# A change to a kernel

A Trainium2 kernel in raw Bass. Each change is traced through the code before it is run; then its result is given, and at the end why.

## The inputs

The reference program's inputs, by name, type and shape:

~~~text
L0_attn_x: float32 [1, 1024, 256]
L0_attn_wq: float32 [256, 256]
L0_attn_wk: float32 [256, 256]
L0_attn_wv: float32 [256, 256]
L0_attn_wo: float32 [256, 256]
L0_ffn_gate_weight: float32 [64, 256]
L0_ffn_w_gate: float32 [64, 256, 96]
L0_ffn_w_up: float32 [64, 256, 96]
L0_ffn_w_down: float32 [64, 96, 256]
~~~

## The kernel

This version passes the check below. Parts that the changes do not touch are left out, as marked.

~~~python
from contextlib import ExitStack
import concourse.bass as bass
from concourse import mybir
F32 = mybir.dt.float32
F32R = mybir.dt.float32r
BF16 = mybir.dt.bfloat16
I32 = mybir.dt.int32
U32 = mybir.dt.uint32
ALU = mybir.AluOpType
ACT = mybir.ActivationFunctionType
AX = mybir.AxisListType
P = 128
N = 1024
D = 256
NT = N // P
DC = D // P
H = 16
DK = D // H
HG = 4
G = H // HG
VW = 32
E = 64
K = 8
I = 96
ROW = D + 1 + 2 * K
TOK, EXP, WGT = D, D + 1, D + 1 + K
W_ROW = DC * 2 * I + D
MASKED = -1.0e30
TAKEN = -3.0e38
EPS = 1e-5
LN_FIRST = 2
PAIRS = N * K
U = 8
STEPS = (PAIRS // P + E) // U
MIN_STEPS = E // U
TILES = STEPS * U + U
NY = 4
BOUNDED = "the tables are made with first slots clamped to PAIRS and experts to E - 1"
A_BANKS = (6, 7)
STAGE_DMAS = 5
A_STEPS = ((0, 1), (2,), (3,), (4,), (5,), (6,), (7,), ())
def a_units(i):
    width = (i + 1) * P
    return [(0, width)] if width <= 512 else [(0, 512), (512, width - 512)]
def halves(kt):
    return [(max(kt * P, lo), lo + 512) for lo in (0, 512) if kt * P < lo + 512]
def wait_turn(eng, semaphore, value):
    if not isinstance(value, int) or value > 0:
        eng.wait_ge(semaphore, value)
def build(nc, x, cos, sin, w_in, w_out, w_exp, out):
    ctx = ExitStack()
    with ctx:
        def sb(name, shape, dt=F32):
            return ctx.enter_context(nc.sbuf_tensor(name, shape, dt))
        def sem(name):
            return ctx.enter_context(nc.semaphore(name))
        def dram(name, shape, dt=F32):
            return nc.dram_tensor(name, shape, dt).ap()
        WIN = 3 * D + E
        qk_parts = dram("qk_parts", [2, 2 * D, N])
# ... lines 61 to 70 left out
        ident_b = sb("ident_b", [P, P], BF16)
        ones_b = sb("ones_b", [P, P], BF16)
        before_b = sb("before_b", [P, P], BF16)
        mask_kq = sb("mask_kq", [P, P], BF16)
        mask_qk = sb("mask_qk", [P, 512], BF16)
# ... lines 76 to 88 left out
        v_aug = sb("v_aug", [P, NT, H, VW])
        qz = sb("qz", [P, 2, HG, N], F32R)
        kz = sb("kz", [P, 2, HG, N], F32R)
        mx = sb("mx", [P, 2, HG, NT])
        mx_low = sb("mx_low", [P, 2, HG, NT // 2])
        neg_hi = sb("neg_hi", [HG * NT, 2, P], F32R)
        neg_lo = sb("neg_lo", [HG * NT, 2, P], F32R)
        probs = sb("probs", [P, 2, HG, N])
        att_raw = sb("att_raw", [P, N])
# ... lines 98 to 104 left out
        chosen = sb("chosen", [P, NT, E], BF16)
# ... lines 106 to 109 left out
        slot_map = replaced
# ... lines 111 to 113 left out
        cnt = sb("cnt", [P, E])
# ... lines 115 to 131 left out
        def part_of(flat, n, width, rows_=P):
            return flat[0:rows_, n * width:(n + 1) * width]
# ... lines 134 to 150 left out
        ps = ctx.enter_context(nc.psum_tensor("ps", [P, 8, 512], F32))
        s_x = [sem(f"x_loaded{t}") for t in range(NT)]
        s_w = sem("weights_loaded")
        s_const = sem("constants_ready")
# ... lines 155 to 157 left out
        s_clear = sem("spare_rows_set")
# ... lines 159 to 167 left out
        s_rope = sem("rope_products")
# ... lines 169 to 172 left out
        s_parts = [sem(f"parts_stored{b}") for b in range(2)]
        s_staged = [sem(f"heads_staged{b}") for b in range(2)]
        s_ap = sem("a_unit_made")
        s_ad = sem("a_unit_used")
        s_mx = sem("maxima_ready")
        s_neg = sem("negmax_ready")
        s_negd = [sem(f"negmax_placed{b}") for b in range(2)]
        s_bp = sem("scores_made")
        s_be = sem("probs_ready")
        s_pv = sem("pv_done")
        s_acc = sem("att_out")
# ... lines 184 to 218 left out
        CONSTS = 8
        a_order = []
        for g in range(-1, G + 1):
            for kt in range(NT):
                if kt == 2 and g >= 1:
                    a_order += [("post", g - 1, q) for q in range(2)]
                if g + 1 < G and g < G:
                    a_order += [("max", g + 1, i, j, u)
                                for j in range(HG) for i in A_STEPS[kt] for u in range(len(a_units(i)))]
            if g + 1 < G:
                a_order.append(("neg", g + 1))
        a_no = {key: n for n, key in enumerate(a_order)}
        def b_no(g, kt, j):
            return (g * NT + kt) * HG + j
        def sum_buf(j):
            return probs[:, j // 2, 2 * (j % 2):2 * (j % 2) + 2, :].rearrange("p a (t d) -> p (a t) d", d=D)
        block = ctx.enter_context(nc.Block())
        @block.sync
        def _(sp):
# ... lines 238 to 241 left out
            for b in range(2):
                for tile, lo, hi, src in ((qz, 64, P, zero), (kz, 64, 96, zero), (kz, 96, 98, ones), (kz, 98, P, zero)):
                    sp.dma_start(tile[lo:hi, b].bitcast(F32).rearrange("p h (a n) -> p (h a) n", n=P),
# ... lines 245 to 251 left out
            for t in range(NT):
                for w, (tile, ready) in enumerate(((part_hi, s_hi), (part_lo, s_lo))):
                    sp.wait_ge(ready, t + 1)
                    sp.dma_start(qk_parts[w].rearrange("(b p) n -> p b n", p=P)[:, :, t * P:(t + 1) * P],
                                 tile[:, t % 2, :].bitcast(F32).rearrange("p (b n) -> p b n", n=P),
                                 ).then_inc(s_parts[t % 2], 16)
            def stage(g):
                if g >= 2:
                    sp.wait_ge(s_bp, b_no(g - 2, NT - 1, HG - 1) + 1)
                for j in range(HG):
                    f = (g * HG + j) * DK
                    q, k = qk_parts[:, f:f + DK, :], qk_parts[:, D + f:D + f + DK, :]
                    qd, kd = qz[:, g % 2, j, :].bitcast(F32), kz[:, g % 2, j, :].bitcast(F32)
                    for dst_rows, src in ((qd[0:32], q), (qd[32:64], q), (kd[0:32], k),
                                          (kd[32:48], k[1]), (kd[48:64], k[0])):
                        sp.dma_start(dst_rows, src).then_inc(s_staged[g % 2], 16)
            def place_negmax(g):
                sp.wait_ge(s_neg, g + 1)
                if g < 2:
                    sp.wait_ge(s_clear, 16 * 8)
                for r, src in ((96, neg_hi), (97, neg_lo)):
                    sp.dma_start(qz[r:r + 1, g % 2, :, :].bitcast(F32).rearrange("o h (i q) -> o (h i) q", q=P),
                                 src[:, g % 2, :].bitcast(F32)).then_inc(s_negd[g % 2], 16)
            for b in range(2):
                sp.wait_ge(s_parts[b], 16 * NT)
            stage(0)
            stage(1)
            place_negmax(0)
            for g in range(1, G):
                place_negmax(g)
                if g + 1 < G:
                    stage(g + 1)
# ... lines 284 to 323 left out
        def _(pool):
            chained = [0]
            def link(ins):
                chained[0] += 1
                ins.then_inc(s_pchain, 1)
                pool.wait_ge(s_pchain, chained[0])
# ... lines 330 to 339 left out
            pool.affine_select(out=ident_b[:, :], in_=ident_b[:, :], compare_op=ALU.not_equal, fill=1.0, base=0,
                               pattern=[[-1, P]], channel_multiplier=1).then_inc(s_const, 1)
            pool.memset(ones_b[:, :], 1.0).then_inc(s_const, 1)
            link(pool.memset(before_b[:, :], 1.0))
            pool.affine_select(out=before_b[:, :], in_=before_b[:, :], compare_op=ALU.is_gt, fill=0.0, base=0,
# ... lines 345 to 377 left out
            def step(s):
                for u in range(1, U + 1):
                    add(s * U + u, u % NY, s * (U // NY) + u // NY)
# ... lines 381 to 395 left out
        def _(act):
# ... lines 397 to 400 left out
            def xT_out(t):
                act.wait_ge(s_xT, t + 1)
                act.activation(xnT[:, :, t * P:(t + 1) * P],
                               ps[:, t % 2, 0:DC * P].rearrange("p (c n) -> p c n", n=P), ACT.Copy).then_inc(s_xTe, 1)
            def v_out(t):
                act.wait_ge(s_proj, t + 1)
                act.activation(v_aug[:, t, :, 0:DK], ps[:, 4 + t % 2, 0:D].rearrange("p (h c) -> p h c", c=DK), ACT.Copy)
                act.activation(logits[:, t, :], ps[:, 4 + t % 2, D:D + E], ACT.Copy).then_inc(s_vlog, 1)
            def hi_out(t):
                act.wait_ge(s_qkT, t + 1)
                if t >= 2:
                    act.wait_ge(s_parts[t % 2], 32 * (t // 2))
                act.activation(part_hi[:, t % 2, :], ps[:, 6 + t % 2, :], ACT.Copy).then_inc(s_hi, 1)
# ... lines 414 to 421 left out
            def exps(g, kt, j):
                n = b_no(g, kt, j)
                act.wait_ge(s_bp, n + 1)
                if kt * HG + j >= 2 * HG or g > 0:
                    act.wait_ge(s_pv, g * NT + kt - 1)
                act.activation(probs[:, kt % 2, j, kt * P:N],
                               ps[:, 2 * (n % 2):2 * (n % 2) + 2, :].rearrange("p a b -> p (a b)")[:, kt * P:N],
                               ACT.Exp, scale=DK ** -0.5).then_inc(s_be, 1)
            def att_out(g):
                act.wait_ge(s_pv, (g + 1) * NT)
                if g >= 1:
                    act.wait_ge(s_ap, a_no[("post", g - 1, 1)] + 1)
                act.activation(att_raw[:, :], ps[:, 4:6, :].rearrange("p a b -> p (a b)"), ACT.Copy).then_inc(s_acc, 1)
            for g in range(G):
                for kt in range(NT):
                    for j in range(HG):
                        exps(g, kt, j)
                    if g == 0 and kt == 0:
                        act.wait_ge(s_d, 1)
                        act.activation(top_e[:, :, :], top_d[:, :, :], ACT.Exp).then_inc(s_e, 1)
                    if g > 0 and kt == 0:
                        att_out(g - 1)
# ... lines 444 to 450 left out
            def tanh(n, b):
                act.wait_ge(s_gu, n + 1)
                wait_turn(act, s_h, n - 1)
                act.activation(th[b], ps[0:I, 2 + b, 0:P], ACT.Tanh, scale=0.5).then_inc(s_th, 1)
            def result(n, u, b, added):
                act.wait_ge(s_dn, n + 1)
                act.wait_ge(s_meta, n + 1)
                wait_turn(act, s_add[u], 16 * added)
                act.activation(y_sb[u], ps[:, 4 + b, 0:D], ACT.Copy, scale=w_slot[u][:, 0:1]).then_inc(s_y, 1)
# ... lines 460 to 471 left out
        def _(pe):
# ... lines 473 to 511 left out
            for t in range(NT):
                pe.matmul(ps[:, 4, 0:E], ones_b[:, :], chosen[:, t, :], start=(t == 0), stop=(t == NT - 1))
            for t in range(NT):
                for s in range(t + 1):
                    last = pe.matmul(ps[:, 5, t * E:(t + 1) * E], before_b[:, :] if s == t else ones_b[:, :],
                                     chosen[:, s, :], start=(s == 0), stop=(s == t))
            last.then_inc(s_cnt, 1)
            def a_free(key):
                n = a_no[key]
                if n >= 2:
                    pe.wait_ge(s_ad, n - 1)
                elif n == 0:
                    pe.wait_ge(s_lo, NT)
                return ps[:, A_BANKS[n % 2], :]
            def max_scores(g, i, j):
                for u, (lo, width) in enumerate(a_units(i)):
                    bank = a_free(("max", g, i, j, u))
                    pe.matmul(bank[:, 0:width], qz[0:96, g % 2, j, i * P:(i + 1) * P],
                              kz[0:96, g % 2, j, lo:lo + width], start=True, stop=True).then_inc(s_ap, 1)
            def neg_transpose(g):
                key = ("neg", g)
                bank = a_free(key)
                pe.wait_ge(s_mx, g + 1)
                pe.transpose(bank[0:HG * NT, 0:P], mx[:, g % 2, :, :].rearrange("p h i -> p (h i)"),
                             ident[:, :]).then_inc(s_ap, 1)
            def scores(g, kt, j):
                n = b_no(g, kt, j)
                if n >= 2:
                    pe.wait_ge(s_be, n - 1)
                else:
                    pe.wait_ge(s_rope, 3 * NT)
                two = ps[:, 2 * (n % 2):2 * (n % 2) + 2, :].rearrange("p a b -> p (a b)")
                for lo, hi in halves(kt):
                    diagonal = lo == kt * P
                    last = pe.matmul(two[:, lo:hi], kz[:, g % 2, j, kt * P:(kt + 1) * P], qz[:, g % 2, j, lo:hi],
                                     start=True, stop=True, skip_group_check=True)
                    if diagonal:
                        last = pe.matmul(two[:, lo:lo + P], ident_b[:, :], mask_kq[:, :], start=False, stop=True,
                                         skip_group_check=True)
                last.then_inc(s_bp, 1)
            def pv(g, kt):
                pe.wait_ge(s_be, b_no(g, kt, HG - 1) + 1)
                if kt == 0 and g >= 1:
                    pe.wait_ge(s_acc, g)
                for lo, hi in halves(kt):
                    for j in range(HG):
                        last = pe.matmul(ps[VW * j:VW * (j + 1), 4 + lo // 512, lo % 512:(hi - 1) % 512 + 1],
                                         v_aug[:, kt, g * HG + j, :], probs[:, kt % 2, j, lo:hi],
                                         start=(kt == 0), stop=True,
                                         skip_group_check=True)
                last.then_inc(s_pv, 1)
            def post(g, q):
                bank = a_free(("post", g, q))
                pe.wait_ge(s_acc, g + 1)
                for t in range(4):
                    last = pe.transpose(bank[:, t * P:(t + 1) * P], att_raw[:, (4 * q + t) * P:(4 * q + t + 1) * P],
                                        ident[:, :])
                last.then_inc(s_ap, 1)
            for g in range(-1, G + 1):
                for kt in range(NT):
                    if kt == 0 and 0 <= g < G:
                        pe.wait_ge(s_negd[g % 2], 32 * (g // 2 + 1))
                    if kt == 0 and g == -1:
                        pe.wait_ge(s_clear, 16 * 8)
                    if kt == 0 and g + 1 < G:
                        pe.wait_ge(s_staged[(g + 1) % 2], 16 * STAGE_DMAS * HG * ((g + 1) // 2 + 1))
                    if kt == 0 and g == 0:
                        pe.wait_ge(s_smap, 1)
                    if kt == 2 and g >= 1:
                        post(g - 1, 0)
                        post(g - 1, 1)
                    for j in range(HG):
                        if 0 <= g < G:
                            scores(g, kt, j)
                        if g + 1 < G:
                            for i in A_STEPS[kt]:
                                max_scores(g + 1, i, j)
                    if 0 <= g < G and kt >= 1:
                        pv(g, kt - 1)
                    if kt == 0 and g >= 1:
                        pv(g - 1, NT - 1)
                if g + 1 < G:
                    neg_transpose(g + 1)
# ... lines 595 to 633 left out
            def down(n, u, b):
                pe.wait_ge(s_h, n + 1)
                pe.matmul(ps[:, 4 + b, 0:D], hh[b], wdn[u], start=True, stop=True).then_inc(s_dn, 1)
# ... lines 637 to 653 left out
        def _(dve):
            chained = [0]
            def link(ins):
                chained[0] += 1
                ins.then_inc(s_vchain, 1)
                dve.wait_ge(s_vchain, chained[0])
# ... lines 660 to 664 left out
            def normalise(t):
                dve.wait_ge(s_rstd, 1 if t < LN_FIRST else 2)
                dve.tensor_scalar(rows[:, t, 0:D], x_sb[:, t, :], moments[:, t, 0:1], rstd[:, t:t + 1],
                                  ALU.subtract, ALU.mult).then_inc(s_xn, 1)
# ... lines 669 to 674 left out
                def table(tab):
                    return tab[:, t, :].rearrange("p (a c) -> p a c", a=1).to_broadcast([P, heads, DK])
# ... lines 677 to 715 left out
            def count_and_map():
                dve.wait_ge(s_cnt, 1)
                link(dve.tensor_copy(cnt[:, :], ps[:, 4, 0:E]))
                link(dve.tensor_tensor_scan(end_e[:, :], ones[:, 0:E], cnt[:, :], 0.0, ALU.mult, ALU.add))
                link(dve.tensor_tensor(base_e[:, :], end_e[:, :], cnt[:, :], ALU.subtract))
                link(dve.scalar_tensor_tensor(slot_map[:, :, :], ps[:, 5, :].rearrange("p (t e) -> p t e", e=E), 1.0,
                                              base_e[:, :].rearrange("p (a e) -> p a e", a=1)
                                              .to_broadcast([P, NT, E]), ALU.add, ALU.add))
                dve.sem_inc(s_smap, 1)
                link(dve.tensor_tensor(slot_map[:, :, :], slot_map[:, :, :], chosen[:, :, :], ALU.mult))
                for t in range(NT):
                    last = dve.max(slot_f[:, t, :], slot_map[:, t, :])
                link(last)
                dve.tensor_scalar(slot_i[:, :, :], slot_f[:, :, :], -1.0, None, ALU.add).then_inc(s_sloti, 1)
            def weights():
                dve.wait_ge(s_e, 1)
                link(dve.tensor_reduce(top_s[:, :], top_e[:, :, :], AX.X, ALU.add))
                link(dve.reciprocal(top_r[:, :], top_s[:, :]))
                dve.scalar_tensor_tensor(rows[:, :, WGT:WGT + K], top_e[:, :, :], 0.5,
                                         top_r[:, :].rearrange("p (t a) -> p t a", a=1).to_broadcast([P, NT, K]),
                                         ALU.mult, ALU.mult).then_inc(s_route, 1)
            def tile_columns():
                link(dve.tensor_scalar(n_i[:, 0, :], cnt[:, :], float(P - 1), None, ALU.add))
                link(dve.tensor_scalar(n_i[:, 1, :], n_i[:, 0, :], P.bit_length() - 1, None, ALU.arith_shift_right))
                link(dve.tensor_scalar(n_e[:, :], n_i[:, 1, :], 1.0, None, ALU.max))
                link(dve.tensor_tensor_scan(t_end[:, :], ones[:, 0:E], n_e[:, :], 0.0, ALU.mult, ALU.add))
                dve.tensor_scalar(steps_f[:, :], t_end[:, E - 1:E], -2.0, None, ALU.add)
                link(dve.tensor_tensor(t_beg[:, :], t_end[:, :], n_e[:, :], ALU.subtract))
                dve.tensor_scalar(steps_i[:, :], steps_f[:, :], U.bit_length() - 1, None, ALU.arith_shift_right)
                dve.scalar_tensor_tensor(shift_e[:, :], t_beg[:, :], -float(P), base_e[:, :], ALU.mult, ALU.add)
                dve.tensor_scalar(is_le[:, 0, :], t_beg[:, :], part[:, 0:1], None, ALU.is_le)
                link(dve.tensor_scalar(is_le[:, 1, :], t_end[:, :], part[:, 0:1], None, ALU.is_le))
                dve.tensor_reduce(col[:, 0:1], is_le[:, 1, :], AX.X, ALU.add)
                link(dve.tensor_tensor(hot[:, :], is_le[:, 0, :], is_le[:, 1, :], ALU.subtract))
                dve.tensor_tensor_reduce(junk_e[:, 0, :], hot[:, :], shift_e[:, :], 1.0, 0.0, ALU.mult, ALU.add,
                                         col[:, 1:2])
                link(dve.tensor_tensor_reduce(junk_e[:, 1, :], hot[:, :], end_e[:, :], 1.0, 0.0, ALU.mult, ALU.add,
                                              col[:, 2:3]))
                dve.tensor_scalar(col[:, 3:4], col[:, 0:1], float(E - 1), None, ALU.min)
                link(dve.scalar_tensor_tensor(col[:, 4:5], part[:, 0:1], float(P), col[:, 1:2], ALU.mult, ALU.add))
                link(dve.tensor_scalar(col[:, 4:5], col[:, 4:5], float(PAIRS), None, ALU.min))
                link(dve.tensor_tensor(col[:, 5:6], col[:, 2:3], col[:, 4:5], ALU.subtract))
                for a, c in enumerate((4, 3, 5)):
                    last = dve.tensor_scalar(spread[:, a, :], ident[:, :], col[:, c:c + 1], None, ALU.mult)
                last.then_inc(s_spread, 1)
            def tables():
                link(dve.memset(tile_row[:, 0::2], PAIRS))
                dve.memset(tile_row[:, 1::2], 0)
                dve.memset(tile_exp[:, :], 0.0)
                link(dve.tensor_copy(tile_out[:, :], part[:, 1:2].to_broadcast([P, TILES])))
                dve.wait_ge(s_spread2, 1)
                dve.tensor_copy(tile_row[0:1, 0:2 * P:2], ps[0:1, 4, 0:P])
                dve.tensor_copy(tile_row[0:1, 1:2 * P:2], ps[0:1, 4, P:2 * P])
                dve.tensor_copy(tile_exp[:, 0:P], ps[:, 4, P:2 * P])
                dve.tensor_scalar(tile_out[:, 0:P], ps[:, 4, 2 * P:3 * P], part[:, 0:1], part[:, 1:2],
                                  ALU.is_le, ALU.mult).then_inc(s_table, 1)
            def use_max(g, i, j):
                for u, (lo, width) in enumerate(a_units(i)):
                    n = a_no[("max", g, i, j, u)]
                    bank = ps[:, A_BANKS[n % 2], 0:width]
                    dve.wait_ge(s_ap, n + 1)
                    if lo + width == (i + 1) * P:
                        dve.tensor_tensor_reduce(bank, bank, mask_qk[:, 512 - width:512], 1.0, TAKEN,
                                                 ALU.add, ALU.max, mx[:, g % 2, j, i:i + 1]).then_inc(s_ad, 1)
                    else:
                        dve.reduce_max(mx_low[:, g % 2, j, i - 4:i - 3], bank, AX.X).then_inc(s_ad, 1)
            def use_neg(g):
                dve.wait_ge(s_ad, a_no[("neg", g)])
                dve.tensor_tensor(mx[:, g % 2, :, 4:8], mx[:, g % 2, :, 4:8], mx_low[:, g % 2, :, :],
                                  ALU.max).then_inc(s_mx, 1)
                n = a_no[("neg", g)]
                dve.wait_ge(s_ap, n + 1)
                bank = ps[0:HG * NT, A_BANKS[n % 2], 0:P]
                link(dve.tensor_scalar(neg_hi[:, g % 2, :], bank, -1.0, None, ALU.mult))
                dve.scalar_tensor_tensor(neg_lo[:, g % 2, :], bank, -1.0, neg_hi[:, g % 2, :].bitcast(F32),
                                         ALU.mult, ALU.subtract).then_inc(s_neg, 1)
                dve.wait_ge(s_neg, g + 1)
                dve.sem_inc(s_ad, 1)
            def use_post(g, q):
                n = a_no[("post", g, q)]
                dve.wait_ge(s_ap, n + 1)
                bank = ps[:, A_BANKS[n % 2], :].rearrange("p (t h c) -> p t h c", h=HG, c=VW)
                link(dve.reciprocal(rec[:, :, :].rearrange("p t (h a) -> p t h a", a=1), bank[:, :, :, DK:DK + 1]))
                dve.tensor_tensor(
                    att[:, 4 * q:4 * q + 4, g * HG * DK:(g + 1) * HG * DK].rearrange("p t (h c) -> p t h c", c=DK),
                    bank[:, :, :, 0:DK],
                    rec[:, :, :].rearrange("p t (h a) -> p t h a", a=1).to_broadcast([P, 4, HG, DK]),
                    ALU.mult).then_inc(s_att, 1)
                dve.wait_ge(s_att, 2 * g + q + 1)
                dve.sem_inc(s_ad, 1)
            for g in range(-1, G + 1):
                for kt in range(NT):
                    if kt == 2 and g >= 1:
                        use_post(g - 1, 0)
                        use_post(g - 1, 1)
                    for j in range(HG):
                        if g + 1 < G:
                            for i in A_STEPS[kt]:
                                use_max(g + 1, i, j)
                    if g == -1 and kt == 0:
                        count_and_map()
                    if g == 0 and kt == 0:
                        weights()
                    if g == 1 and kt == 0:
                        tile_columns()
                if g + 1 < G:
                    use_neg(g + 1)
# ... lines 823 to 835 left out
            def rows_out(n, b):
                dve.wait_ge(s_T, n + 1)
                wait_turn(dve, s_gu, n - 1)
                dve.tensor_copy(xgT[b], ps[:, b, 0:DC * P]).then_inc(s_Te, 1)
# ... lines 840 to 870 left out
def kernel(**inputs):
# ... lines 872 to 878 left out
    sin = np.repeat(np.sin(ang), 2, axis=1).astype(f32) * np.tile(np.array([-1, 1], f32), DK // 2)
    def by_tile(a):
        return np.ascontiguousarray(a.reshape(NT, P, DK).transpose(1, 0, 2))
# ... lines 882 to 893 left out
    args = [nc.dram_tensor(k, v.shape, mybir.dt.from_np(v.dtype), kind="ExternalInput").ap() for k, v in arrays.items()]
    out = nc.dram_tensor("out", (N, D), F32, kind="ExternalOutput").ap()
# ... lines 896 to 899 left out
~~~

## The check

Each version is built for the chip and then run in the instruction-level simulator with its race detector on. The run must end, and the outputs must be finite and agree with the reference within bounds. A version can fail by a data race, a semaphore race, a deadlock, NaN or inf, wrong values, a read of memory that it has not written, or a refusal by the build. The simulator fills memory that was never written with NaN and refuses most reads of bytes that still belong to an earlier tile.

## Change 1, to the kernel above

~~~diff
--- before.py
+++ after.py
@@ -36,14 +36,40 @@
 TILES = STEPS * U + U
 NY = 4
 BOUNDED = "the tables are made with first slots clamped to PAIRS and experts to E - 1"
-A_BANKS = (6, 7)
-STAGE_DMAS = 5
-A_STEPS = ((0, 1), (2,), (3,), (4,), (5,), (6,), (7,), ())
+B_BANKS, PV_BANK, A_BANKS = (0, 1, 2), 3, (5, 6, 7)
+HALF = N // 2
+CT = NT // 2
+A_START = 6
 def a_units(i):
     width = (i + 1) * P
     return [(0, width)] if width <= 512 else [(0, 512), (512, width - 512)]
 def halves(kt):
-    return [(max(kt * P, lo), lo + 512) for lo in (0, 512) if kt * P < lo + 512]
+    return [(max(kt * P, lo), lo + HALF) for lo in (0, HALF) if kt * P < lo + HALF]
+def attention_order():
+    jobs = [(i, j) for i in reversed(range(NT)) for j in range(HG)]
+    at = {}
+    for g in range(-1, G + 1):
+        left, taken, passed = list(jobs), 0, 0
+        work = HG * NT * (NT + 1) // 2
+        skipped = sum(n // HG + 1 for n in range(A_START))
+        for step in range(NT):
+            for j in range(HG):
+                here = at[(g, step, j)] = []
+                passed += step + 1
+                if step == 1 and j == 0 and g >= 0 and g < G:
+                    here.append(("neg", g, 0))
+                if step == 2 and j == 0 and g >= 1:
+                    here += [("post", g - 1, q) for q in range(2)]
+                if g + 1 >= G:
+                    continue
+                share = 1 if g < 0 else (passed - skipped) / (work - skipped - NT)
+                while left and taken < share * work:
+                    i, h = left.pop(0)
+                    taken += i + 1
+                    here += [("max", g + 1, i, h, u) for u in range(len(a_units(i)))]
+                    if (i, h) == ((CT, HG - 1) if g < 0 else (CT - 1, 2)):
+                        here.append(("neg", g + 1, 1))
+    return at
 def wait_turn(eng, semaphore, value):
     if not isinstance(value, int) or value > 0:
         eng.wait_ge(semaphore, value)
@@ -70,6 +96,7 @@
         ones = sb("ones", [P, P])
         ident_b = sb("ident_b", [P, P], BF16)
         ones_b = sb("ones_b", [P, P], BF16)
+        zero_b = sb("zero_b", [P, P], BF16)
         before_b = sb("before_b", [P, P], BF16)
         mask_kq = sb("mask_kq", [P, P], BF16)
         mask_qk = sb("mask_qk", [P, 512], BF16)
@@ -87,12 +114,12 @@
         part_hi = sb("part_hi", [P, 2, 4 * P], F32R)
         part_lo = sb("part_lo", [P, 2, 4 * P], F32R)
         v_aug = sb("v_aug", [P, NT, H, VW])
-        qz = sb("qz", [P, 2, HG, N], F32R)
-        kz = sb("kz", [P, 2, HG, N], F32R)
-        mx = sb("mx", [P, 2, HG, NT])
-        mx_low = sb("mx_low", [P, 2, HG, NT // 2])
-        neg_hi = sb("neg_hi", [HG * NT, 2, P], F32R)
-        neg_lo = sb("neg_lo", [HG * NT, 2, P], F32R)
+        qz = sb("qz", [P, 2, 2, HG, HALF], F32R)
+        kz = sb("kz", [P, 2, 2, HG, HALF], F32R)
+        mx = sb("mx", [P, 2, 2, HG, CT])
+        mx_low = sb("mx_low", [P, 2, HG, CT])
+        neg_hi = sb("neg_hi", [HG * CT, 2, 2, P], F32R)
+        neg_lo = sb("neg_lo", [HG * CT, 2, 2, P], F32R)
         probs = sb("probs", [P, 2, HG, N])
         att_raw = sb("att_raw", [P, N])
         rec = sb("rec", [P, 4, HG])
@@ -171,12 +198,13 @@
         s_hi = sem("hi_ready")
         s_lo = sem("lo_ready")
         s_parts = [sem(f"parts_stored{b}") for b in range(2)]
-        s_staged = [sem(f"heads_staged{b}") for b in range(2)]
+        s_sq = [[sem(f"q_staged{b}{c}") for c in range(2)] for b in range(2)]
+        s_sk = [[sem(f"k_staged{b}{c}") for c in range(2)] for b in range(2)]
         s_ap = sem("a_unit_made")
         s_ad = sem("a_unit_used")
         s_mx = sem("maxima_ready")
         s_neg = sem("negmax_ready")
-        s_negd = [sem(f"negmax_placed{b}") for b in range(2)]
+        s_negd = [[sem(f"negmax_placed{b}{c}") for c in range(2)] for b in range(2)]
         s_bp = sem("scores_made")
         s_be = sem("probs_ready")
         s_pv = sem("pv_done")
@@ -216,20 +244,20 @@
         s_all = sem("all_added")
         s_fin = [sem(f"final_sum{i}") for i in range(2)]
         s_out = sem("stored")
-        CONSTS = 8
-        a_order = []
-        for g in range(-1, G + 1):
-            for kt in range(NT):
-                if kt == 2 and g >= 1:
-                    a_order += [("post", g - 1, q) for q in range(2)]
-                if g + 1 < G and g < G:
-                    a_order += [("max", g + 1, i, j, u)
-                                for j in range(HG) for i in A_STEPS[kt] for u in range(len(a_units(i)))]
-            if g + 1 < G:
-                a_order.append(("neg", g + 1))
-        a_no = {key: n for n, key in enumerate(a_order)}
-        def b_no(g, kt, j):
-            return (g * NT + kt) * HG + j
+        CONSTS = 9
+        a_at = attention_order()
+        a_order = [unit for units in a_at.values() for unit in units]
+        a_no = {unit: n for n, unit in enumerate(a_order)}
+        def a_bank(unit):
+            return ps[:, A_BANKS[a_no[unit] % len(A_BANKS)], :]
+        b_order = [(g, kt, j, lo) for g in range(G) for kt in reversed(range(NT)) for j in range(HG)
+                   for lo, _ in halves(kt)]
+        b_numbers = {unit: n for n, unit in enumerate(b_order)}
+        def b_no(g, kt, j, lo=None):
+            return b_numbers[(g, kt, j, halves(kt)[-1][0] if lo is None else lo)]
+        def head_rows(tile, g, j, tile_no, rows_):
+            c, t = divmod(tile_no, CT)
+            return tile[0:rows_, g % 2, c, j, t * P:(t + 1) * P]
         def sum_buf(j):
             return probs[:, j // 2, 2 * (j % 2):2 * (j % 2) + 2, :].rearrange("p a (t d) -> p (a t) d", d=D)
         block = ctx.enter_context(nc.Block())
@@ -241,7 +269,7 @@
             sp.wait_ge(s_zero, 2)
             for b in range(2):
                 for tile, lo, hi, src in ((qz, 64, P, zero), (kz, 64, 96, zero), (kz, 96, 98, ones), (kz, 98, P, zero)):
-                    sp.dma_start(tile[lo:hi, b].bitcast(F32).rearrange("p h (a n) -> p (h a) n", n=P),
+                    sp.dma_start(tile[lo:hi, b].bitcast(F32).rearrange("p c h (a n) -> p (c h a) n", n=P),
                                  src[lo:hi, 0:P].rearrange("p (a n) -> p a n", a=1)
                                  .to_broadcast([hi - lo, HG * NT, P])).then_inc(s_clear, 16)
             for j in range(NY):
@@ -249,38 +277,58 @@
                     sp.dma_start(y_acc[j][r:r + 3 * P, :].rearrange("(p a) d -> p (a d)", a=3),
                                  zero[:, :]).then_inc(s_zeroed, 16)
             sp.dma_start(slots[PAIRS:PAIRS + P, :], zero[:, 0:ROW]).then_inc(s_zeroed, 16)
-            for t in range(NT):
+            def store_parts(t):
                 for w, (tile, ready) in enumerate(((part_hi, s_hi), (part_lo, s_lo))):
                     sp.wait_ge(ready, t + 1)
                     sp.dma_start(qk_parts[w].rearrange("(b p) n -> p b n", p=P)[:, :, t * P:(t + 1) * P],
                                  tile[:, t % 2, :].bitcast(F32).rearrange("p (b n) -> p b n", n=P),
                                  ).then_inc(s_parts[t % 2], 16)
-            def stage(g):
-                if g >= 2:
-                    sp.wait_ge(s_bp, b_no(g - 2, NT - 1, HG - 1) + 1)
-                for j in range(HG):
-                    f = (g * HG + j) * DK
-                    q, k = qk_parts[:, f:f + DK, :], qk_parts[:, D + f:D + f + DK, :]
-                    qd, kd = qz[:, g % 2, j, :].bitcast(F32), kz[:, g % 2, j, :].bitcast(F32)
-                    for dst_rows, src in ((qd[0:32], q), (qd[32:64], q), (kd[0:32], k),
-                                          (kd[32:48], k[1]), (kd[48:64], k[0])):
-                        sp.dma_start(dst_rows, src).then_inc(s_staged[g % 2], 16)
-            def place_negmax(g):
-                sp.wait_ge(s_neg, g + 1)
+            def stage_k(g, c):
+                f, n = D + g * HG * DK, slice(c * HALF, (c + 1) * HALF)
+                for r, w in ((0, 0), (16, 1), (32, 1), (48, 0)):
+                    sp.dma_start(kz[r:r + DK, g % 2, c, :, :].bitcast(F32),
+                                 qk_parts[w, f:f + HG * DK, n].rearrange("(j f) n -> f j n", j=HG),
+                                 ).then_inc(s_sk[g % 2][c], 16)
+            def stage_q(g, c):
+                f, n = g * HG * DK, slice(c * HALF, (c + 1) * HALF)
+                for r, w in ((0, 0), (16, 1), (32, 0), (48, 1)):
+                    sp.dma_start(qz[r:r + DK, g % 2, c, :, :].bitcast(F32),
+                                 qk_parts[w, f:f + HG * DK, n].rearrange("(j f) n -> f j n", j=HG),
+                                 ).then_inc(s_sq[g % 2][c], 16)
+            def place_negmax(g, c):
+                sp.wait_ge(s_neg, 2 * g + 2 - c)
                 if g < 2:
                     sp.wait_ge(s_clear, 16 * 8)
                 for r, src in ((96, neg_hi), (97, neg_lo)):
-                    sp.dma_start(qz[r:r + 1, g % 2, :, :].bitcast(F32).rearrange("o h (i q) -> o (h i) q", q=P),
-                                 src[:, g % 2, :].bitcast(F32)).then_inc(s_negd[g % 2], 16)
+                    sp.dma_start(qz[r:r + 1, g % 2, c, :, :].bitcast(F32).rearrange("o h (i q) -> o (h i) q", q=P),
+                                 src[:, g % 2, c, :].bitcast(F32)).then_inc(s_negd[g % 2][c], 16)
+            for t in range(NT):
+                store_parts(t)
+                if t == CT:
+                    for b in range(2):
+                        sp.wait_ge(s_parts[b], 16 * CT)
+                    stage_k(0, 0)
             for b in range(2):
                 sp.wait_ge(s_parts[b], 16 * NT)
-            stage(0)
-            stage(1)
-            place_negmax(0)
-            for g in range(1, G):
-                place_negmax(g)
-                if g + 1 < G:
-                    stage(g + 1)
+            stage_q(0, 1)
+            stage_k(0, 1)
+            stage_q(0, 0)
+            for c in (1, 0):
+                stage_k(1, c)
+                stage_q(1, c)
+            for c in (1, 0):
+                place_negmax(0, c)
+            for g in range(G - 1):
+                if g + 2 < G:
+                    sp.wait_ge(s_bp, b_no(g, CT, HG - 1) + 1)
+                    stage_k(g + 2, 1)
+                place_negmax(g + 1, 1)
+                if g + 2 < G:
+                    sp.wait_ge(s_bp, b_no(g, 0, HG - 1) + 1)
+                    stage_q(g + 2, 1)
+                    stage_k(g + 2, 0)
+                    stage_q(g + 2, 0)
+                place_negmax(g + 1, 0)
             sp.wait_ge(s_zeroed, 16 * (3 * NY + 1))
             sp.wait_ge(s_res, NT)
             sp.dma_start(y_acc[0][0:N, :].rearrange("(t p) d -> p t d", p=P), x_sb[:, :, :]).then_inc(s_resd, 16)
@@ -340,6 +388,7 @@
             pool.affine_select(out=ident_b[:, :], in_=ident_b[:, :], compare_op=ALU.not_equal, fill=1.0, base=0,
                                pattern=[[-1, P]], channel_multiplier=1).then_inc(s_const, 1)
             pool.memset(ones_b[:, :], 1.0).then_inc(s_const, 1)
+            pool.memset(zero_b[:, :], 0.0).then_inc(s_const, 1)
             link(pool.memset(before_b[:, :], 1.0))
             pool.affine_select(out=before_b[:, :], in_=before_b[:, :], compare_op=ALU.is_gt, fill=0.0, base=0,
                                pattern=[[1, P]], channel_multiplier=-1).then_inc(s_const, 1)
@@ -419,27 +468,30 @@
                 if t >= 1:
                     hi_out(t - 1)
             hi_out(NT - 1)
-            def exps(g, kt, j):
-                n = b_no(g, kt, j)
-                act.wait_ge(s_bp, n + 1)
-                if kt * HG + j >= 2 * HG or g > 0:
-                    act.wait_ge(s_pv, g * NT + kt - 1)
-                act.activation(probs[:, kt % 2, j, kt * P:N],
-                               ps[:, 2 * (n % 2):2 * (n % 2) + 2, :].rearrange("p a b -> p (a b)")[:, kt * P:N],
-                               ACT.Exp, scale=DK ** -0.5).then_inc(s_be, 1)
+            def exps(g, step, j):
+                kt = NT - 1 - step
+                if step >= 2 or g > 0:
+                    act.wait_ge(s_pv, g * NT + step - 1)
+                for lo, hi in halves(kt):
+                    n = b_no(g, kt, j, lo)
+                    act.wait_ge(s_bp, n + 1)
+                    act.activation(probs[:, step % 2, j, lo:hi],
+                                   ps[:, B_BANKS[n % len(B_BANKS)], lo % HALF:(hi - 1) % HALF + 1],
+                                   ACT.Exp, scale=DK ** -0.5).then_inc(s_be, 1)
             def att_out(g):
                 act.wait_ge(s_pv, (g + 1) * NT)
                 if g >= 1:
                     act.wait_ge(s_ap, a_no[("post", g - 1, 1)] + 1)
-                act.activation(att_raw[:, :], ps[:, 4:6, :].rearrange("p a b -> p (a b)"), ACT.Copy).then_inc(s_acc, 1)
+                act.activation(att_raw[:, :], ps[:, PV_BANK:PV_BANK + 2, :].rearrange("p a b -> p (a b)"),
+                               ACT.Copy).then_inc(s_acc, 1)
             for g in range(G):
-                for kt in range(NT):
+                for step in range(NT):
                     for j in range(HG):
-                        exps(g, kt, j)
-                    if g == 0 and kt == 0:
+                        exps(g, step, j)
+                    if g == 0 and step == 0:
                         act.wait_ge(s_d, 1)
                         act.activation(top_e[:, :, :], top_d[:, :, :], ACT.Exp).then_inc(s_e, 1)
-                    if g > 0 and kt == 0:
+                    if g > 0 and step == 0:
                         att_out(g - 1)
             att_out(G - 1)
             for t in range(NT):
@@ -510,56 +562,66 @@
             pe.wait_ge(s_vlog, NT)
             pe.wait_ge(s_rope, 3 * NT)
             for t in range(NT):
-                pe.matmul(ps[:, 4, 0:E], ones_b[:, :], chosen[:, t, :], start=(t == 0), stop=(t == NT - 1))
+                pe.matmul(ps[:, 3, 0:E], ones_b[:, :], chosen[:, t, :], start=(t == 0), stop=(t == NT - 1))
             for t in range(NT):
                 for s in range(t + 1):
-                    last = pe.matmul(ps[:, 5, t * E:(t + 1) * E], before_b[:, :] if s == t else ones_b[:, :],
+                    last = pe.matmul(ps[:, 4, t * E:(t + 1) * E], before_b[:, :] if s == t else ones_b[:, :],
                                      chosen[:, s, :], start=(s == 0), stop=(s == t))
             last.then_inc(s_cnt, 1)
-            def a_free(key):
-                n = a_no[key]
-                if n >= 2:
-                    pe.wait_ge(s_ad, n - 1)
+            def a_free(unit):
+                n = a_no[unit]
+                if n >= len(A_BANKS):
+                    pe.wait_ge(s_ad, n - len(A_BANKS) + 1)
                 elif n == 0:
                     pe.wait_ge(s_lo, NT)
-                return ps[:, A_BANKS[n % 2], :]
-            def max_scores(g, i, j):
-                for u, (lo, width) in enumerate(a_units(i)):
-                    bank = a_free(("max", g, i, j, u))
-                    pe.matmul(bank[:, 0:width], qz[0:96, g % 2, j, i * P:(i + 1) * P],
-                              kz[0:96, g % 2, j, lo:lo + width], start=True, stop=True).then_inc(s_ap, 1)
-            def neg_transpose(g):
-                key = ("neg", g)
-                bank = a_free(key)
-                pe.wait_ge(s_mx, g + 1)
-                pe.transpose(bank[0:HG * NT, 0:P], mx[:, g % 2, :, :].rearrange("p h i -> p (h i)"),
+                return a_bank(unit)
+            def max_scores(g, i, j, u):
+                lo, width = a_units(i)[u]
+                bank = a_free(("max", g, i, j, u))
+                pe.matmul(bank[:, 0:width], head_rows(qz, g, j, i, 96), kz[0:96, g % 2, lo // HALF, j, 0:width],
+                          start=True, stop=True).then_inc(s_ap, 1)
+            def neg_transpose(g, c):
+                bank = a_free(("neg", g, c))
+                if c == 1:
+                    pe.wait_ge(s_mx, g + 1)
+                else:
+                    pe.wait_ge(s_ad, a_no[("max", g, 0, HG - 1, 0)] + 1)
+                pe.transpose(bank[0:HG * CT, 0:P], mx[:, g % 2, c, :, :].rearrange("p h i -> p (h i)"),
                              ident[:, :]).then_inc(s_ap, 1)
             def scores(g, kt, j):
-                n = b_no(g, kt, j)
-                if n >= 2:
-                    pe.wait_ge(s_be, n - 1)
-                else:
-                    pe.wait_ge(s_rope, 3 * NT)
-                two = ps[:, 2 * (n % 2):2 * (n % 2) + 2, :].rearrange("p a b -> p (a b)")
                 for lo, hi in halves(kt):
-                    diagonal = lo == kt * P
-                    last = pe.matmul(two[:, lo:hi], kz[:, g % 2, j, kt * P:(kt + 1) * P], qz[:, g % 2, j, lo:hi],
+                    n = b_no(g, kt, j, lo)
+                    if n >= len(B_BANKS):
+                        pe.wait_ge(s_be, n - len(B_BANKS) + 1)
+                    else:
+                        pe.wait_ge(s_rope, 3 * NT)
+                    a, b = lo % HALF, (hi - 1) % HALF + 1
+                    bank = ps[:, B_BANKS[n % len(B_BANKS)], :]
+                    last = pe.matmul(bank[:, a:b], head_rows(kz, g, j, kt, P), qz[:, g % 2, lo // HALF, j, a:b],
                                      start=True, stop=True, skip_group_check=True)
-                    if diagonal:
-                        last = pe.matmul(two[:, lo:lo + P], ident_b[:, :], mask_kq[:, :], start=False, stop=True,
+                    if lo == kt * P:
+                        last = pe.matmul(bank[:, a:a + P], ident_b[:, :], mask_kq[:, :], start=False, stop=True,
                                          skip_group_check=True)
-                last.then_inc(s_bp, 1)
-            def pv(g, kt):
-                pe.wait_ge(s_be, b_no(g, kt, HG - 1) + 1)
-                if kt == 0 and g >= 1:
-                    pe.wait_ge(s_acc, g)
-                for lo, hi in halves(kt):
+                    last.then_inc(s_bp, 1)
+            def pv(g, step, half):
+                kt = NT - 1 - step
+                if half == 0:
+                    pe.wait_ge(s_be, b_no(g, kt, HG - 1) + 1)
+                    if step == 0:
+                        if g >= 1:
+                            pe.wait_ge(s_acc, g)
+                        for b in range(2):
+                            pe.matmul(ps[:, PV_BANK + b, :], zero_b[:, :], mask_qk[:, :], start=True, stop=True)
+                ranges = halves(kt)
+                last = None
+                if half == 0 or len(ranges) == 2:
+                    lo, hi = ranges[-1 - half]
                     for j in range(HG):
-                        last = pe.matmul(ps[VW * j:VW * (j + 1), 4 + lo // 512, lo % 512:(hi - 1) % 512 + 1],
-                                         v_aug[:, kt, g * HG + j, :], probs[:, kt % 2, j, lo:hi],
-                                         start=(kt == 0), stop=True,
-                                         skip_group_check=True)
-                last.then_inc(s_pv, 1)
+                        last = pe.matmul(ps[VW * j:VW * (j + 1), PV_BANK + lo // HALF, lo % HALF:(hi - 1) % HALF + 1],
+                                         v_aug[:, kt, g * HG + j, :], probs[:, step % 2, j, lo:hi],
+                                         start=False, stop=True, skip_group_check=True)
+                if half == len(ranges) - 1:
+                    last.then_inc(s_pv, 1)
             def post(g, q):
                 bank = a_free(("post", g, q))
                 pe.wait_ge(s_acc, g + 1)
@@ -567,31 +629,30 @@
                     last = pe.transpose(bank[:, t * P:(t + 1) * P], att_raw[:, (4 * q + t) * P:(4 * q + t + 1) * P],
                                         ident[:, :])
                 last.then_inc(s_ap, 1)
+            make = {"max": max_scores, "neg": neg_transpose, "post": post}
+            pe.wait_ge(s_clear, 16 * 8)
             for g in range(-1, G + 1):
-                for kt in range(NT):
-                    if kt == 0 and 0 <= g < G:
-                        pe.wait_ge(s_negd[g % 2], 32 * (g // 2 + 1))
-                    if kt == 0 and g == -1:
-                        pe.wait_ge(s_clear, 16 * 8)
-                    if kt == 0 and g + 1 < G:
-                        pe.wait_ge(s_staged[(g + 1) % 2], 16 * STAGE_DMAS * HG * ((g + 1) // 2 + 1))
-                    if kt == 0 and g == 0:
+                for step in range(NT):
+                    kt = NT - 1 - step
+                    if step == 0 and 0 <= g < G:
+                        pe.wait_ge(s_negd[g % 2][1], 32 * (g // 2 + 1))
+                    if kt == CT - 1 and 0 <= g < G:
+                        pe.wait_ge(s_negd[g % 2][0], 32 * (g // 2 + 1))
+                    if step == 0 and g == 0:
                         pe.wait_ge(s_smap, 1)
-                    if kt == 2 and g >= 1:
-                        post(g - 1, 0)
-                        post(g - 1, 1)
                     for j in range(HG):
                         if 0 <= g < G:
                             scores(g, kt, j)
-                        if g + 1 < G:
-                            for i in A_STEPS[kt]:
-                                max_scores(g + 1, i, j)
-                    if 0 <= g < G and kt >= 1:
-                        pv(g, kt - 1)
-                    if kt == 0 and g >= 1:
-                        pv(g - 1, NT - 1)
-                if g + 1 < G:
-                    neg_transpose(g + 1)
+                        for kind, *what in a_at[(g, step, j)]:
+                            if kind == "max" and what[1:] == [NT - 1, 0, 0]:
+                                for c in range(2):
+                                    pe.wait_ge(s_sq[what[0] % 2][c], 64 * (what[0] // 2 + 1))
+                                    pe.wait_ge(s_sk[what[0] % 2][c], 64 * (what[0] // 2 + 1))
+                            make[kind](*what)
+                        if j % 2 == 1 and 0 <= g < G and step >= 1:
+                            pv(g, step - 1, j // 2)
+                        if j % 2 == 1 and g >= 1 and step == 0:
+                            pv(g - 1, NT - 1, j // 2)
             pe.wait_ge(s_spread, 1)
             pe.matmul(ps[:, 4, 0:3 * P], ones[:, :], spread[:, :, :].rearrange("p a b -> p (a b)"),
                       start=True, stop=True).then_inc(s_spread2, 1)
@@ -715,10 +776,10 @@
             link(dve.tensor_copy(rows[:, :, TOK:TOK + 1], tok_i[:, :].rearrange("p (t a) -> p t a", a=1)))
             def count_and_map():
                 dve.wait_ge(s_cnt, 1)
-                link(dve.tensor_copy(cnt[:, :], ps[:, 4, 0:E]))
+                link(dve.tensor_copy(cnt[:, :], ps[:, 3, 0:E]))
                 link(dve.tensor_tensor_scan(end_e[:, :], ones[:, 0:E], cnt[:, :], 0.0, ALU.mult, ALU.add))
                 link(dve.tensor_tensor(base_e[:, :], end_e[:, :], cnt[:, :], ALU.subtract))
-                link(dve.scalar_tensor_tensor(slot_map[:, :, :], ps[:, 5, :].rearrange("p (t e) -> p t e", e=E), 1.0,
+                link(dve.scalar_tensor_tensor(slot_map[:, :, :], ps[:, 4, :].rearrange("p (t e) -> p t e", e=E), 1.0,
                                               base_e[:, :].rearrange("p (a e) -> p a e", a=1)
                                               .to_broadcast([P, NT, E]), ALU.add, ALU.add))
                 dve.sem_inc(s_smap, 1)
@@ -769,32 +830,33 @@
                 dve.tensor_copy(tile_exp[:, 0:P], ps[:, 4, P:2 * P])
                 dve.tensor_scalar(tile_out[:, 0:P], ps[:, 4, 2 * P:3 * P], part[:, 0:1], part[:, 1:2],
                                   ALU.is_le, ALU.mult).then_inc(s_table, 1)
-            def use_max(g, i, j):
-                for u, (lo, width) in enumerate(a_units(i)):
-                    n = a_no[("max", g, i, j, u)]
-                    bank = ps[:, A_BANKS[n % 2], 0:width]
-                    dve.wait_ge(s_ap, n + 1)
-                    if lo + width == (i + 1) * P:
-                        dve.tensor_tensor_reduce(bank, bank, mask_qk[:, 512 - width:512], 1.0, TAKEN,
-                                                 ALU.add, ALU.max, mx[:, g % 2, j, i:i + 1]).then_inc(s_ad, 1)
-                    else:
-                        dve.reduce_max(mx_low[:, g % 2, j, i - 4:i - 3], bank, AX.X).then_inc(s_ad, 1)
-            def use_neg(g):
-                dve.wait_ge(s_ad, a_no[("neg", g)])
-                dve.tensor_tensor(mx[:, g % 2, :, 4:8], mx[:, g % 2, :, 4:8], mx_low[:, g % 2, :, :],
-                                  ALU.max).then_inc(s_mx, 1)
-                n = a_no[("neg", g)]
-                dve.wait_ge(s_ap, n + 1)
-                bank = ps[0:HG * NT, A_BANKS[n % 2], 0:P]
-                link(dve.tensor_scalar(neg_hi[:, g % 2, :], bank, -1.0, None, ALU.mult))
-                dve.scalar_tensor_tensor(neg_lo[:, g % 2, :], bank, -1.0, neg_hi[:, g % 2, :].bitcast(F32),
+            def use_max(g, i, j, u):
+                unit = ("max", g, i, j, u)
+                lo, width = a_units(i)[u]
+                bank = a_bank(unit)[:, 0:width]
+                dve.wait_ge(s_ap, a_no[unit] + 1)
+                if lo + width == (i + 1) * P:
+                    dve.tensor_tensor_reduce(bank, bank, mask_qk[:, HALF - width:HALF], 1.0, TAKEN, ALU.add, ALU.max,
+                                             mx[:, g % 2, i // CT, j, i % CT:i % CT + 1]).then_inc(s_ad, 1)
+                else:
+                    dve.reduce_max(mx_low[:, g % 2, j, i % CT:i % CT + 1], bank, AX.X).then_inc(s_ad, 1)
+                if (i, j, u) == (CT, HG - 1, len(a_units(i)) - 1):
+                    dve.wait_ge(s_ad, a_no[unit] + 1)
+                    dve.tensor_tensor(mx[:, g % 2, 1, :, :], mx[:, g % 2, 1, :, :], mx_low[:, g % 2, :, :],
+                                      ALU.max).then_inc(s_mx, 1)
+            def use_neg(g, c):
+                unit = ("neg", g, c)
+                dve.wait_ge(s_ap, a_no[unit] + 1)
+                bank = a_bank(unit)[0:HG * CT, 0:P]
+                link(dve.tensor_scalar(neg_hi[:, g % 2, c, :], bank, -1.0, None, ALU.mult))
+                dve.scalar_tensor_tensor(neg_lo[:, g % 2, c, :], bank, -1.0, neg_hi[:, g % 2, c, :].bitcast(F32),
                                          ALU.mult, ALU.subtract).then_inc(s_neg, 1)
-                dve.wait_ge(s_neg, g + 1)
+                dve.wait_ge(s_neg, 2 * g + 2 - c)
                 dve.sem_inc(s_ad, 1)
             def use_post(g, q):
-                n = a_no[("post", g, q)]
-                dve.wait_ge(s_ap, n + 1)
-                bank = ps[:, A_BANKS[n % 2], :].rearrange("p (t h c) -> p t h c", h=HG, c=VW)
+                unit = ("post", g, q)
+                dve.wait_ge(s_ap, a_no[unit] + 1)
+                bank = a_bank(unit).rearrange("p (t h c) -> p t h c", h=HG, c=VW)
                 link(dve.reciprocal(rec[:, :, :].rearrange("p t (h a) -> p t h a", a=1), bank[:, :, :, DK:DK + 1]))
                 dve.tensor_tensor(
                     att[:, 4 * q:4 * q + 4, g * HG * DK:(g + 1) * HG * DK].rearrange("p t (h c) -> p t h c", c=DK),
@@ -803,23 +865,18 @@
                     ALU.mult).then_inc(s_att, 1)
                 dve.wait_ge(s_att, 2 * g + q + 1)
                 dve.sem_inc(s_ad, 1)
+            use = {"max": use_max, "neg": use_neg, "post": use_post}
             for g in range(-1, G + 1):
-                for kt in range(NT):
-                    if kt == 2 and g >= 1:
-                        use_post(g - 1, 0)
-                        use_post(g - 1, 1)
+                for step in range(NT):
                     for j in range(HG):
-                        if g + 1 < G:
-                            for i in A_STEPS[kt]:
-                                use_max(g + 1, i, j)
-                    if g == -1 and kt == 0:
+                        for kind, *what in a_at[(g, step, j)]:
+                            use[kind](*what)
+                    if g == -1 and step == 0:
                         count_and_map()
-                    if g == 0 and kt == 0:
+                    if g == 0 and step == 1:
                         weights()
-                    if g == 1 and kt == 0:
+                    if g == 1 and step == 1:
                         tile_columns()
-                if g + 1 < G:
-                    use_neg(g + 1)
             tables()
             for t in range(NT):
                 dve.wait_ge(s_op, t + 1)
~~~

### Trace

1. Hunks in diff order.
- Constants and `attention_order`: new lists of A units ("max", "neg", "post"). B banks are 0, 1, 2, PV banks are 3 and 4, A banks are 5, 6, 7.
- SBUF: `zero_b` is added. `qz`, `kz`, `mx`, `neg_hi` and `neg_lo` gain a column-half index c.
- Semaphores: `s_staged` becomes `s_sq`/`s_sk` per buffer and half; `s_negd` gains c. `CONSTS` goes from 8 to 9.
- SP: four staging DMAs per tensor half, an early `stage_k(0, 0)`, and `place_negmax` per half.
- Pool: `zero_b` memset.
- ACT: one exp per bank, kt descending; `att_out` reads banks 3 and 4.
- PE: counts go to banks 3 and 4, scores to single banks, PV is zeroed first and then accumulates, and A units follow `a_at`.
- DVE: same units in the same order; `weights` and `tile_columns` move to step 1.

2. Does the schedule emit every unit? `work` = 144, `skipped` = 4*1+2*2 = 8, so the divisor is 144-8-8 = 128. For g = -1, share is 1 and all jobs land at (-1,0,0), with ("neg",0,1) after job (4,3). For g = 0, `passed` is 1..4 in step 0 (negative share, nothing), then 6, 8, 10; the first job (7,0) comes at (0,1,2). At the end share is 136/128 > 1, so `left` empties. ("neg",g,0) stands at (g,1,0), after every ("max",g,...) of the previous trip. Neg order is therefore (0,1),(0,0),(1,1),(1,0)..., which agrees with `2 * g + 2 - c`.

3. A-bank reuse: unit n uses bank 5+n%3 and `pe.wait_ge(s_ad, n - len(A_BANKS) + 1)` asks that unit n-3 be used. Unit 3 waits for 1. Each max, neg and post adds exactly 1 to `s_ad`, and DVE walks the same dictionary. Bank 5 first held odd projections, which `pe.wait_ge(s_vlog, NT)` drains; banks 6 and 7 sit behind `pe.wait_ge(s_lo, NT)` at n = 0, as before.

4. Maxima. Upper tiles: after unit (4,3,1), DVE waits `s_ad`, merges `mx_low` into `mx[...,1,...]` and increments `s_mx`; the transpose waits `s_mx >= g+1`. For c = 0 the transpose waits for unit (0,3) on `s_ad`. Both read 16 columns and write 16 partitions, the new height of `neg_hi`. The rewrite of `neg_hi[g%2,c]` for g+2 follows a transpose that PE issues after waiting `s_negd[g % 2][c]` for g, so the placing DMA has read it.

5. Can early `stage_k(0, 0)` be released by tile 4's stores instead of tile 2's? `s_parts[0]` receives 32 each from tiles 0, 2 and 4, and SP asks only 64 after issuing tile 4. The Trainium skill's DMA page says that increments of DMAs in flight on a shared semaphore mix, so this count needs an ordering. ACT's `hi_out(4)` runs only after `act.wait_ge(s_parts[t % 2], 32 * (t // 2))`, that is 64, and SP stores tile 4 only after `s_hi >= 5`. Tiles 0 and 2 were complete before tile 4's first increment. `s_parts[1]` holds only tiles 1 and 3, exactly 64. Columns 0..511 are therefore in DRAM.

6. Staged contents: k rows are hi, lo, lo, hi and q rows hi, lo, hi, lo, the same four products as before. Source `"(j f) n -> f j n"` is [16,4,512], as is the destination. Four DMAs give 64 per group, matching `64 * (what[0] // 2 + 1)`. The guard is met at unit [7,0,0], before any read. The clear view has 2*4*4 = 32 blocks, equal to `HG * NT`.

7. Is staging over live operands possible? `stage_k(g+2, 1)` waits for scores (g,4,3); later scores of g use kt 3..0, which read only kz half 0. q halves and kz half 0 wait for (g,0,3)'s last unit (lo = 512). Max units of g precede these on PE, and matmuls complete in program order. `place_negmax(3, 1)` writes buffer 1, whose scores of g = 1 SP itself waited for in trip 1. A second stage on a semaphore follows PE's wait on the first.

8. Liveness across SP, PE, DVE and ACT. PE step 0 of g = 0 needs `s_negd[0][1]`: neg(0,1) was emitted in g = -1, so it arrives. neg(0,0) is at (0,1,0) and its rows are needed at step 4. In trip g, SP waits neg(g+1,1), emitted late in PE group g; those PE steps need only `s_negd[g%2][0]`, placed before the trip. `stage_q(g+2, ...)` precedes `place_negmax(g+1, 0)` on SP and needs only (g,0,3), so the first max of g+2 cannot block it. DVE reaches `count_and_map` after all group 0 maxima, none of which needs `s_smap`. `weights` waits `s_e`, which ACT supplies after step-0 exps. No cycle appears.

9. B units: kt >= 4 gives one per head, kt <= 3 two. For kt = 3 the ranges are 384..512 and 512..1024; bank columns are 384..512 and 0..512. PE waits `s_be >= n - 2` before reusing n's bank; ACT increments once per unit in `b_order`. The mask lands where `lo == kt * P`, always the first range. For probs, step 2 waits `s_pv >= g*NT+1`, i.e. step 0 consumed; g = 1 step 0 waits 7, i.e. step 6 of group 0.

10. PV: descending kt first covers columns 896..1023 only, all in bank 4, so a start flag there would leave bank 3 uncovered. Two full-bank matmuls with `zero_b` write zero and set every bit; later `start=False` matmuls add. The PSUM page of the Trainium skill gives just this accumulate rule. `mask_qk` is finite, so its product with zero is zero. PE's use follows DVE's earlier use of that mask through `s_ad`. For kt >= 4 half 0 increments `s_pv` and half 1 issues nothing; for kt < 4 half 1 increments: one per step.

11. Reuse of banks 3 and 4: counts run after `s_vlog` and `s_rope` are full; the first zeroing follows `s_smap`, which DVE raises after reading both. Later zeroing waits `s_acc >= g`. The final `spread` matmul into bank 4 follows `post(G-1)`, which waited `s_acc >= G`. Which earlier code used bank 3 is in the left-out `project`/`rotate`; old scores took it on the same `s_rope` wait.

12. `zero_b`: the memset increments `s_const` and `CONSTS` grows by one to match; the PE wait itself is left out. PE already needs `before_b`, made later on Pool, under that count. SBUF grows by 256 bytes for `zero_b` and 2048 for the two neg tensors; the total cannot be formed. Later views of `qz`/`kz`, if any, are left out too.

13. Weighing: no printed line fails. The riskiest new access is the early read of `qk_parts` in `stage_k(0, 0)`, closed by `act.wait_ge(s_parts[t % 2], 32 * (t // 2))`; next is reversed PV accumulation, closed by the zero matmuls. Remaining doubt lies in space and left-out waits. The forecast is that the version passes.

Verdict before the run: it passes the check (chance of passing: 86 in 100).

### Result

The version passed the check.

## Why change 1 passed

A near version deadlocked:

~~~text
DeadlockException: Deadlock detected!
simulate(): machine quiescent with 16 timeline(s) still parked — deadlock:
  core 0 I-1043: parked on SemWait { wait: SyncWait { sync_type: semaphore, id: 146, ant_name: Some("scores_made"), wait_mode: sem_ge_imm, wait_value: Some(1), wait_reg: None }, receive_overhead_ns: 8 }
  core 0 I-151: parked on SemWait { wait: SyncWait { sync_type: semaphore, id: 141, ant_name: Some("negmax_ready"), wait_mode: sem_ge_imm, wait_value: Some(1), wait_reg: None }, receive_overhead_ns: 0 }
[cut]
~~~

From that version to this one:

~~~diff
--- before.py
+++ after.py
@@ -68,5 +68,5 @@
                     taken += i + 1
                     here += [("max", g + 1, i, h, u) for u in range(len(a_units(i)))]
-                    if (i, h) == (CT - 1, 2) or (i, h) == (CT, HG - 1) and g < 0:
+                    if (i, h) == ((CT, HG - 1) if g < 0 else (CT - 1, 2)):
                         here.append(("neg", g + 1, 1))
     return at
~~~

The place most easily broken is the A-unit list. `a_no = {unit: n for n, unit in enumerate(a_order)}` keeps one number per key, so each unit must stand in the list once. The line that keeps this is `if (i, h) == ((CT, HG - 1) if g < 0 else (CT - 1, 2)):`, which picks exactly one job per group.

In the near version both tests hold for g = -1, so `("neg", 0, 1)` is appended after job (4, 3) and again after (3, 2). Jobs with i from 7 to 4 make 32 units, 0 to 31. The first copy sits at index 32, three max units follow, and the second copy sits at 36, so `a_no` holds 36.

At the first copy PE asks `s_ad` for 36 - 3 + 1 = 34 while DVE can have given only 32. DVE's `use_neg` asks `s_ap` for 37 while PE has made only 32. Neither moves, so `s_neg` stays at 0. The `negmax_ready` wait for 1 is the one in `place_negmax(0, 1)`. PE never reaches scores, so the `scores_made` wait for 1 is likely ACT's first exp. The PE and DVE parks are likely in the cut part. In the passing version the key has number 32 and PE asks only for 30. The rule comes from the code.

On a chip. No chip run of this version is shown, and a pass in the simulator leaves that open.

The trace in hindsight. The forecast was right. Step 2 placed `("neg",0,1)` after job (4,3), step 3 matched the PE and DVE counts, and step 8 followed the waits between the engines. None of them asked whether a key could occur twice, though the dictionary numbering depends on that; this is the fault of the near version. Recounted: 144, 8 and 128 in step 2, the 64 of step 5, the 32 blocks of step 6 and the 2048 bytes of step 12 all hold. Step 10's finite `mask_qk` and step 12's constant wait rest on left-out lines, as does bank 3's earlier use in step 11. The passing run settles these doubts, and the space doubt, for the simulator and the build only.

To carry over. When a generated schedule is numbered through a dictionary and two engines wait on those numbers, check for every group, the prologue included, that each key is appended exactly once; a repeated key takes its last number and the first use then waits for work queued behind it.
